# Graded expert schedule: places after the first twelve alternate between high-count and low-count ranks, with the room table, the place-to-rank table and the one-hot order matrix rebuilt to match

A Trainium2 kernel in raw Bass, reviewed for correctness before it was run.

## The reference

~~~python
import numpy as np
import jax
import jax.numpy as jnp
def _softmax(x, axis=-1):
    return jax.nn.softmax(x, axis=axis)
def _gelu(x):
    return jax.nn.gelu(x, approximate=True)
def _silu(x):
    return jax.nn.silu(x)
def _sigmoid(x):
    return jax.nn.sigmoid(x)
def _layernorm(x, axis=-1, eps=1e-05):
    m = jnp.mean(x, axis=axis, keepdims=True)
    v = jnp.var(x, axis=axis, keepdims=True)
    return (x - m) / jnp.sqrt(v + eps)
def _scatter_add(tgt, idx, src, axis=0):
    return tgt.at[idx].add(src)
def _segment_sum(src, seg, n):
    return jax.ops.segment_sum(src, seg, n)
kernel_name = 'mk_seq_preln_d1_jaxref_r8_daf3a8'
def setup_inputs(seed: int=0):
    np.random.seed(seed)
    _w = jnp.asarray
    def _L0_attn_setup():
        import jax, jax.numpy as jnp
        import numpy as np
        D_MODEL = 256
        N_HEADS = 16
        HEAD_DIM = D_MODEL // N_HEADS
        WINDOW = 32
        G = 16
        LN_EPS = 1e-05
        def _sparse_mask(T, dtype=jnp.float32):
            i = jnp.arange(T)[:, None]
            j = jnp.arange(T)[None, :]
            band = (j <= i) & (j >= i - WINDOW + 1)
            neg = jnp.array(-jnp.inf, dtype)
            mask = jnp.full((G + T, G + T), neg, dtype)
            mask = mask.at[:G, :].set(0.0)
            mask = mask.at[:, :G].set(0.0)
            mask = mask.at[G:, G:].set(jnp.where(band, jnp.array(0.0, dtype), neg))
            return mask
        key = jax.random.key(seed)
        ks = jax.random.split(key, 6)
        B, T, D = (2, 256, D_MODEL)
        s = 1.0 / np.sqrt(D)
        return {'x': jax.random.normal(ks[0], (B, T, D), jnp.float32), 'global_tokens': jax.random.normal(ks[1], (1, G, D), jnp.float32) * 0.02, 'ln_scale': jnp.ones((D,), jnp.float32), 'ln_bias': jnp.zeros((D,), jnp.float32), 'Wq': jax.random.normal(ks[2], (D, D), jnp.float32) * s, 'Wk': jax.random.normal(ks[3], (D, D), jnp.float32) * s, 'Wv': jax.random.normal(ks[4], (D, D), jnp.float32) * s, 'Wo': jax.random.normal(ks[5], (D, D), jnp.float32) * s}
    _L0_attn_in = _L0_attn_setup()
    def _L0_ffn_setup():
        import jax, jax.numpy as jnp
        import numpy as np
        TOP_K = 6
        CAP_FACTOR = 2
        def _shared_swiglu(x, wg, wu, wd):
            return jax.nn.silu(x @ wg.T) * (x @ wu.T) @ wd.T
        key = jax.random.key(seed)
        ks = jax.random.split(key, 8)
        B, S, D, E, F, FS = (4, 256, 256, 64, 176, 352)
        scale = jnp.float32(0.02)
        return {'hidden_states': jax.random.normal(ks[0], (B, S, D), jnp.float32), 'gate_w': jax.random.normal(ks[1], (E, D), jnp.float32) * scale, 'w_gate': jax.random.normal(ks[2], (E, F, D), jnp.float32) * scale, 'w_up': jax.random.normal(ks[3], (E, F, D), jnp.float32) * scale, 'w_down': jax.random.normal(ks[4], (E, D, F), jnp.float32) * scale, 'sh_gate': jax.random.normal(ks[5], (FS, D), jnp.float32) * scale, 'sh_up': jax.random.normal(ks[6], (FS, D), jnp.float32) * scale, 'sh_down': jax.random.normal(ks[7], (D, FS), jnp.float32) * scale}
    _L0_ffn_in = _L0_ffn_setup()
    _d = {'L0_attn_x': _L0_attn_in['x'], 'L0_attn_global_tokens': _L0_attn_in['global_tokens'], 'L0_attn_ln_scale': _L0_attn_in['ln_scale'], 'L0_attn_ln_bias': _L0_attn_in['ln_bias'], 'L0_attn_Wq': _L0_attn_in['Wq'], 'L0_attn_Wk': _L0_attn_in['Wk'], 'L0_attn_Wv': _L0_attn_in['Wv'], 'L0_attn_Wo': _L0_attn_in['Wo'], 'L0_ffn_gate_w': _L0_ffn_in['gate_w'], 'L0_ffn_w_gate': _L0_ffn_in['w_gate'], 'L0_ffn_w_up': _L0_ffn_in['w_up'], 'L0_ffn_w_down': _L0_ffn_in['w_down'], 'L0_ffn_sh_gate': _L0_ffn_in['sh_gate'], 'L0_ffn_sh_up': _L0_ffn_in['sh_up'], 'L0_ffn_sh_down': _L0_ffn_in['sh_down']}
    _x0 = _d['L0_attn_x']
    _d['L0_attn_x'] = jax.random.normal(jax.random.fold_in(jax.random.key(seed), 1), (1, 2048, 256), dtype=_x0.dtype)
    del _x0
    return _d
def reference(L0_attn_x, L0_attn_global_tokens, L0_attn_ln_scale, L0_attn_ln_bias, L0_attn_Wq, L0_attn_Wk, L0_attn_Wv, L0_attn_Wo, L0_ffn_gate_w, L0_ffn_w_gate, L0_ffn_w_up, L0_ffn_w_down, L0_ffn_sh_gate, L0_ffn_sh_up, L0_ffn_sh_down):
    def _L0_attn_ref(x, global_tokens, ln_scale, ln_bias, Wq, Wk, Wv, Wo):
        import jax, jax.numpy as jnp
        import numpy as np
        D_MODEL = 256
        N_HEADS = 16
        HEAD_DIM = D_MODEL // N_HEADS
        WINDOW = 32
        G = 16
        LN_EPS = 1e-05
        def _sparse_mask(T, dtype=jnp.float32):
            i = jnp.arange(T)[:, None]
            j = jnp.arange(T)[None, :]
            band = (j <= i) & (j >= i - WINDOW + 1)
            neg = jnp.array(-jnp.inf, dtype)
            mask = jnp.full((G + T, G + T), neg, dtype)
            mask = mask.at[:G, :].set(0.0)
            mask = mask.at[:, :G].set(0.0)
            mask = mask.at[G:, G:].set(jnp.where(band, jnp.array(0.0, dtype), neg))
            return mask
        B, T, D = x.shape
        residual = x
        mu = jnp.mean(x, axis=-1, keepdims=True)
        var = jnp.mean(jnp.square(x - mu), axis=-1, keepdims=True)
        xn = (x - mu) * jax.lax.rsqrt(var + LN_EPS) * ln_scale + ln_bias
        g = jnp.broadcast_to(global_tokens, (B, G, D))
        xg = jnp.concatenate([g, xn], axis=1)
        def proj(W):
            return (xg @ W.T).reshape(B, G + T, N_HEADS, HEAD_DIM)
        Q, K, V = (proj(Wq), proj(Wk), proj(Wv))
        scale = HEAD_DIM ** (-0.5)
        scores = jnp.einsum('bqhd,bkhd->bhqk', Q, K) * scale
        scores = scores + _sparse_mask(T, scores.dtype)[None, None]
        attn = jax.nn.softmax(scores, axis=-1)
        out = jnp.einsum('bhqk,bkhd->bqhd', attn, V).reshape(B, G + T, D)
        out = out[:, G:] @ Wo.T
        return out + residual
    def _L0_ffn_ref(hidden_states, gate_w, w_gate, w_up, w_down, sh_gate, sh_up, sh_down):
        import jax, jax.numpy as jnp
        import numpy as np
        TOP_K = 6
        CAP_FACTOR = 2
        def _shared_swiglu(x, wg, wu, wd):
            return jax.nn.silu(x @ wg.T) * (x @ wu.T) @ wd.T
        B, S, D = hidden_states.shape
        E = gate_w.shape[0]
        x = hidden_states.reshape(-1, D)
        N = x.shape[0]
        A = N * TOP_K
        C = CAP_FACTOR * ((A + E - 1) // E)
        scores = jax.nn.softmax(x @ gate_w.T, axis=-1)
        topk_w, topk_idx = jax.lax.top_k(scores, TOP_K)
        topk_w = topk_w / (topk_w.sum(-1, keepdims=True) + 1e-20)
        flat_e = topk_idx.reshape(-1)
        flat_w = topk_w.reshape(-1)
        order = jnp.argsort(flat_e)
        se = flat_e[order]
        st = order // TOP_K
        sw = flat_w[order]
        counts = jnp.bincount(flat_e, length=E)
        offsets = jnp.cumsum(counts) - counts
        pos = jnp.arange(A) - offsets[se]
        valid = pos < C
        pos_c = jnp.minimum(pos, C - 1)
        buf = jnp.zeros((E, C, D), x.dtype).at[se, pos_c].add(jnp.where(valid[:, None], x[st], jnp.zeros((), x.dtype)))
        g = jnp.einsum('ecd,efd->ecf', buf, w_gate)
        u = jnp.einsum('ecd,efd->ecf', buf, w_up)
        eo = jnp.einsum('ecf,edf->ecd', jax.nn.silu(g) * u, w_down)
        gathered = eo[se, pos_c] * (sw * valid.astype(sw.dtype))[:, None]
        y = jnp.zeros_like(x).at[st].add(gathered).reshape(B, S, D)
        return y + _shared_swiglu(hidden_states, sh_gate, sh_up, sh_down)
    x = L0_attn_x
    x = x + _L0_attn_ref(_layernorm(x, axis=-1), L0_attn_global_tokens, L0_attn_ln_scale, L0_attn_ln_bias, L0_attn_Wq, L0_attn_Wk, L0_attn_Wv, L0_attn_Wo)
    x = x + _L0_ffn_ref(_layernorm(x, axis=-1), L0_ffn_gate_w, L0_ffn_w_gate, L0_ffn_w_up, L0_ffn_w_down, L0_ffn_sh_gate, L0_ffn_sh_up, L0_ffn_sh_down)
    return x
_drawn_inputs = setup_inputs
def setup_inputs(seed=0):
    import zlib
    import numpy as np
    out = dict(_drawn_inputs(seed))
    spreads = {'L0_attn_ln_scale': (1.0, 0.2), 'L0_attn_ln_bias': (0.0, 0.1)}
    factors = {'L0_attn_global_tokens': 26.376,
     'L0_ffn_gate_w': 8.0,
     'L0_ffn_w_gate': 8.0,
     'L0_ffn_w_up': 8.0,
     'L0_ffn_w_down': 8.0,
     'L0_ffn_sh_gate': 5.791,
     'L0_ffn_sh_up': 5.729,
     'L0_ffn_sh_down': 5.73}
    for name, (base, spread) in spreads.items():
        noise = np.random.default_rng([zlib.crc32(name.encode()), seed]).standard_normal(out[name].shape)
        drawn = base * np.exp(spread * noise) if base else spread * noise
        out[name] = jnp.asarray(drawn.astype(out[name].dtype))
    for name, factor in factors.items():
        out[name] = (out[name] * factor).astype(out[name].dtype)
    return out
~~~

## The kernel before

This version passed the check below.

Parts that the change does not touch are left out, as marked.

~~~python
from contextlib import ExitStack
import concourse.bass as bass
from concourse import mybir
F32 = mybir.dt.float32
BF16 = mybir.dt.bfloat16
I32 = mybir.dt.int32
U32 = mybir.dt.uint32
ALU = mybir.AluOpType
ACT = mybir.ActivationFunctionType
AX = mybir.AxisListType
P = 128
T, D = 2048, 256
NT = T // P
DC = D // P
H, HD, G, WIN = 16, 16, 16, 32
BLK = 64
NB = P // BLK
WK = WIN + BLK
NK = WK + G
RG = 4
NJ = H // RG
HV = HD + 1
EX, TOPK, F, FS = 64, 6, 176, 352
CAP = 2 * ((T * TOPK + EX - 1) // EX)
MAIN = 256
TPE = CAP // P
FT = F - P
W1C = 2 * P + 64 + FT
META = D
ROW = 272
ZW = 2176
ZN = EX * P * ROW // (P * ZW)
LN_EPS = 1e-5
SM_SCALE = float(HD) ** -0.5
NEG = -1e30
BIG = 1 << 15
UN = 4
FC = 3
NL = 2
NTL = 4
NPAIR = (NT - NL - NTL) // 2
NTP = NTL // 2
NQ = NT // 4
WARM = (10, 3, 2)
PIECES = ((0, 1), (1, 3), (4, 4), (8, 4), (12, 4))
NORMED = (0, 1, NQ, 2 * NQ)
BY_DVE = range(2, 6)
FSP = FC * P
AHEAD = 12
LEVELS = ((1, 128), (2, 124), (2, 116), (6, 108), (7, 104), (7, 100), (7, 96), (7, 92), (3, 88), (5, 84), (5, 80))
HALF = [P] * AHEAD + [h for n, h in LEVELS for _ in range(n)]
KEY = 1 << 18
WSLOT = 2 * W1C + 2 * D
class Step:
    def __init__(self, off, i=None, coef=0):
        self.off, self.i, self.coef = off, i, coef
    def __add__(self, n):
        return Step(self.off + n, self.i, self.coef)
    def __sub__(self, n):
        return self + -n
    def times(self, per, n=0):
        const = per * self.off + n
        return const if self.i is None else self.i * (per * self.coef) + const
    def turn(self, per, n=0, ring=UN):
        const = per * (self.off // ring) + n
        return const if self.i is None else self.i * (per * self.coef // ring) + const
    @property
    def slot(self):
        return self.off % UN
    @property
    def odd(self):
        return self.off % 2
    def first(self, n=1):
        return self.i is None and self.off < n
def build(nc, x, glob, ln_s, ln_b, wq, wk, wv, wo, gate, w1, w2, shg, shu, shd, out):
    rows = nc.dram_tensor("expert_rows", (EX * CAP, ROW), F32, kind="Internal").ap()
    acc_a = nc.dram_tensor("acc_a", (T, D), F32, kind="Internal").ap()
    acc_b = nc.dram_tensor("acc_b", (T, D), F32, kind="Internal").ap()
    with ExitStack() as ctx:
        def sb(name, shape, dt=F32):
            return ctx.enter_context(nc.sbuf_tensor(name, shape, dt))
        def sem(name):
            return ctx.enter_context(nc.semaphore(name))
        def sem2(name, n=2):
            return [sem(f"{name}{j}") for j in range(n)]
        PS = ctx.enter_context(nc.psum_tensor("PS", [P, 8, 512], F32))
        passed = sem("passed")
        def hold(e, sm, value):
            e.wait_ge(sm, value)
            if not isinstance(value, int):
                e.sem_inc(passed, 1)
        ident = sb("ident", [P, P])
        tri = sb("tri", [P, P], BF16)
        ones = sb("ones", [P, P], BF16)
        mask = sb("mask", [P, NB, NK])
        parity = sb("parity", [P, 2])
        iota_e = sb("iota_e", [P, EX])
        token1 = sb("token1", [P, NT])
        lns = sb("lns", [P, 2, DC])
# ... lines 100 to 105 left out
        XN = sb("XN", [P, 2, D])
# ... lines 107 to 116 left out
        stats3 = sb("stats3", [P, 6])
        mv3 = sb("mv3", [P, 2])
        rstd3 = sb("rstd3", [P, 1])
        veps = sb("veps", [P, 1])
        power = sb("power", [P, NT])
        xnT = sb("xnT", [P, 2, DC, P])
        QT = sb("QT", [P, 2, DC, NB, 2, BLK])
        KW = sb("KW", [P, 2, DC, NB, NK])
        VS = sb("VS", [P, UN, H, HV])
        VW = sb("VW", [P, UN, NB, H, HV])
        SMX = sb("SMX", [P, NT * D])
        SM = SMX[:, 0:2 * H * NK].rearrange("p (t h k) -> p t h k", t=2, h=H)
        XA = SMX[:, :].rearrange("p (t d) -> p t d", t=NT)
        smax = sb("smax", [P, 2, H])
        PT = sb("PT", [P, RG, NJ, P])
        rden = sb("rden", [P, H])
        AO = sb("AO", [P, 2, D])
        AOT = sb("AOT", [P, 2, DC, P])
        X1 = sb("X1", [P, NT, D])
        XR = sb("XR", [P, UN, ROW])
        X2T = sb("X2T", [P, NT, DC, P])
        gmax = sb("gmax", [P, 1])
        gexp = sb("gexp", [P, EX])
        gsum = sb("gsum", [P, 1])
        etop = sb("etop", [P, TOPK])
        esum = sb("esum", [P, 1])
        wsum = sb("wsum", [P, 1])
        winv = sb("winv", [P, 1])
        top = sb("top", [P, 8])
        topi = sb("topi", [P, 8], U32)
        hot = sb("hot", [P, 2, TOPK, EX], BF16)
        half = sb("half", [P, TOPK // 2, EX], BF16)
        hotp = sb("hotp", [P, TOPK, EX])
        M = sb("M", [P, 2, EX], BF16)
        Macc = sb("Macc", [P, EX], BF16)
        place = sb("place", [P, TOPK])
        over = sb("over", [P, TOPK])
        slotf = sb("slotf", [P, TOPK])
        slot = sb("slot", [P, UN, TOPK], I32)
        expert_col = sb("expert_col", [EX, P])
        tie = sb("tie", [EX, EX])
        room = sb("room", [1, EX])
        count_e = sb("count_e", [EX, 1])
        diag = sb("diag", [EX, EX])
        key_row = sb("key_row", [EX, EX])
        key_col = sb("key_col", [EX, 1])
        above = sb("above", [EX, EX])
        rank = sb("rank", [EX, 1])
        at_rank = sb("at_rank", [EX, EX])
        by_rank = sb("by_rank", [P, EX])
        ids = sb("ids", [1, EX], I32)
        excess = sb("excess", [1, EX])
        most = sb("most", [1, 1])
        spill = sb("spill", [1, 1])
        crowded = sb("crowded", [1, 1], I32)
        TH = sb("TH", [P, FC, P])
        SG1 = sb("SG1", [P, FC, P])
        SH = sb("SH", [P, FC, P])
        TH2 = sb("TH2", [P, FC, 2 * P])
        SG2 = sb("SG2", [P, FC, 2 * P])
        SH2 = sb("SH2", [P, FC, 2 * P])
        W1 = sb("W1", [P, UN, DC, W1C])
        W2 = sb("W2", [P, UN, 2, D])
        XG = sb("XG", [P, UN, 2, ROW])
        XET = sb("XET", [P, 2, DC, MAIN])
        hit = sb("hit", [P, 2, TOPK])
        wsel = sb("wsel", [P, UN, 2])
        lost = sb("lost", [P, 2])
        dest = sb("dest", [P, UN, 2], I32)
        SL = sb("SL", [P, 2, 2, MAIN])
        HE = sb("HE", [P, 2, 2, MAIN])
        YE = sb("YE", [P, UN, 2, D])
        zero = sb("zero", [P, ZW])
        XB = sb("XB", [P, NT, D])
        XB_flat = XB[:, :, :].rearrange("p t d -> p (t d)")
        VW_flat = VW[:, :, :, :, :].rearrange("p u n h v -> p (u n h v)")
        lent = [(XB_flat, k) for k in range(3)] + [(zero[:, :], 0)] + [(SMX[:, :], k) for k in range(3)] + [(VW_flat, 0)]
        def w1_home(j):
            if j < UN:
                return W1[:, j]
            flat, k = lent[j - UN]
            return flat[:, k * WSLOT:k * WSLOT + 2 * W1C].rearrange("p (c n) -> p c n", c=DC)
        def w2_home(j):
            if j < UN:
                return W2[:, j]
# ... lines 202 to 236 left out
        cnt_done, order_const = sem("cnt_done"), sem("order_const")
        rank_ready, order_done, order_ready = sem("rank_ready"), sem("order_done"), sem("order_ready")
        routed = sem("routed")
        g_done, u_done = sem("g_done"), sem("u_done")
# ... lines 241 to 281 left out
        LB, LP, LC, LD, LE, LF = 1, 2, 3, 4, 5, 6
# ... lines 283 to 297 left out
        def pair_home(p):
            return (SG2, 6) if p in (NPAIR - 1, NPAIR + 1) else (SH2, 7)
        def vw_all(b):
            return 48 * (b // UN + 1) - (16 if b % UN == 0 else 0)
        def in_flight(engine, step, even):
            if not even:
# ... lines 304 to 319 left out
        def has(e, end):
            return e.i is not None or 0 <= e.off < end
        def even_half(e):
            return P
        def graded_half(e):
            return HALF[e.off]
        def moved(half):
            return (half + 15) // 16 * 16
        def home(e):
            return e.off % AHEAD
        def adds_before(e, nt):
            return e.turn(32) if nt == 2 else e.turn(16, 16 * EX // UN)
        def sums_before(e, nt):
            return e.times(2) if nt == 2 else e.times(1, EX)
        def quarter(v, q):
            return v[0:T, :].rearrange("(p t) d -> p t d", p=P)[:, q * NQ:(q + 1) * NQ, :]
        def held(v, q):
            return v[:, q * NQ:(q + 1) * NQ, :]
        TAIL = (4, 7)
        NE = 3
# ... lines 340 to 345 left out
        def _(sp):
# ... lines 347 to 435 left out
            with sp.Else():
                for p in range(EX - UN):
                    sp.wait_ge(et_done, p + 1)
                    sp.wait_ge(idx_ready, p + 1)
                    n = p + UN
                    expert_rows(n if n < AHEAD else expert(n), n % UN, 0, 2, HALF[n])
                    if p + AHEAD < EX:
                        sp.wait_ge(dn_done, p + 1)
# ... lines 444 to 455 left out
        def _(pe):
            def warm(n):
                for _ in range(n):
                    pe.matmul(PS[0:WK, 5, 0:P], ident[:, 0:WK], ident[:, :], start=True, stop=True)
            pe.wait_ge(ident_ready, 1)
            warm(WARM[0])
# ... lines 462 to 473 left out
            def queries_keys(a, e1):
                if a > 0:
                    pe.wait_ge(qk_evac, a)
                else:
                    pe.wait_ge(wq_loaded, 16)
                pe.wait_ge(xt_evac, a + 1)
# ... lines 480 to 487 left out
            def step(s):
                a, b1, b2, c, d1, d2, e1, e2 = (s - k for k in (0, LB, LP, LC, LD, LE, LE, LF))
                if live(b1):
                    pe.wait_ge(qk_evac, b1 + 1)
                    if b1 == 0:
                        pe.wait_ge(glob_evac, 1)
                    else:
                        pe.wait_ge(s_read, RG * b1)
                    if b1 > 1:
                        pe.wait_ge(pt_evac, RG * (b1 - 1))
                    for half in range(2):
                        for k in range(DC):
                            for w in range(NB):
                                for g in (2 * half, 2 * half + 1):
                                    r = slice(32 * g, 32 * g + 32)
                                    mm = pe.matmul(S_ps[:, g, NB * k + w, :],
                                                   QT[r, b1 % 2, k, w].rearrange("p e q -> p (e q)"),
                                                   KW[r, b1 % 2, k, w, :], start=True, stop=True)
                        mm.then_inc(s_done, 1)
                if live(d1):
# ... lines 508 to 516 left out
                if live(a):
                    if a in BY_DVE:
                        pe.wait_ge(xn_by_dve, a - BY_DVE.start + 1)
                    else:
                        pe.wait_ge(xn_ready, a + 1 - (len(BY_DVE) if a >= BY_DVE.stop else 0))
                    if c >= 0:
                        pe.wait_ge(ao_ready, c + 1)
                    if a == 0:
                        pe.wait_ge(ident_ready, 1)
                    else:
                        pe.wait_ge(xt_evac, a)
                    for k in range(DC):
# ... lines 529 to 566 left out
                if live(b2):
                    transposes(0)
                    transposes(1)
                if live(a) or live(c):
                    if a > 0:
                        pe.wait_ge(v_evac, min(a, NT))
# ... lines 573 to 580 left out
                if live(c):
# ... lines 582 to 584 left out
                    for k in range(DC):
                        mm = pe.matmul(WO_ps, AOT[:, c % 2, k, :], wo_s[:, k, :], start=(k == 0), stop=(k == DC - 1))
                if live(a) or live(c):
                    mm.then_inc(vo_done, 1)
                if a == 0:
# ... lines 590 to 597 left out
                if live(d2):
                    pe.wait_ge(m_ready, d2 + 1)
                    if d2 > 0:
                        pe.wait_ge(macc_ready, d2)
                    pe.matmul(pos_ps, tri[:, :], M[:, d2 % 2, :], start=True, stop=False)
                    pe.matmul(pos_ps, ones[:, :], Macc[:, :], start=False, stop=True).then_inc(pos_done, 1)
                if live(b2):
                    transposes(2)
# ... lines 606 to 618 left out
                if live(b2):
# ... lines 620 to 625 left out
                    for n in range(RG):
                        pe.wait_ge(pt_evac, RG * b2 + n + 1)
                        for k in range(DC):
                            for e in range(2):
                                h = 8 * k + 2 * n + e
                                for q in range(NB):
                                    mm = pe.matmul(O_ps[q * BLK:(q + 1) * BLK, h, :],
                                                   PT[0:NK, n, NB * k + q, e * BLK:(e + 1) * BLK],
                                                   VW[0:NK, b2 % UN, q, h, :], start=True, stop=True)
                        mm.then_inc(pv_done, 1)
            def pair_gate(p):
                b = NL + 2 * p
                if p == 0:
                    pe.wait_ge(pt_evac, RG * NT)
                else:
                    pe.wait_ge(sg2_ready, 2 * min(p, NPAIR))
                    if p > NPAIR:
# ... lines 643 to 659 left out
            def pair_down(p):
                pe.wait_ge(sh2_ready, 2 * p + 2)
                if p == NPAIR - 1:
                    pe.wait_ge(pos_read, NT)
                else:
                    pe.wait_ge(sh_add, NL + 2 * min(p, NPAIR))
                hid, ps = pair_home(p)
# ... lines 667 to 673 left out
            B = NT - 1
            def placed(d2):
# ... lines 676 to 679 left out
                pe.matmul(last_pos_ps, tri[:, :], M[:, d2 % 2, :], start=True, stop=False)
                pe.matmul(last_pos_ps, ones[:, :], Macc[:, :], start=False, stop=True).then_inc(pos_done, 1)
            def rows_turned(d1):
                pe.wait_ge(x2_ready, d1 + 1)
# ... lines 684 to 755 left out
            for p in range(3, NPAIR):
                if p == 3:
                    pe.wait_ge(macc_ready, NT)
                    pe.wait_ge(gexp_ready, NT)
                    pe.wait_ge(topi_ready, NT)
                    pe.matmul(cnt_ps, ones[:, :], Macc[:, :], start=True, stop=True).then_inc(cnt_done, 1)
                if p == 4:
                    pe.wait_ge(rank_ready, 1)
                    pe.wait_ge(x2t_evac, NT)
                    pe.matmul(order_ps, expert_col[:, :], at_rank[:, :], start=True, stop=True)
                    pe.matmul(sorted_ps, count_e[:, :], at_rank[:, :], start=True, stop=True).then_inc(order_done, 1)
                pair_gate(p)
                pair_up(p, pair_halves())
# ... lines 769 to 772 left out
            def experts(nt, end, half):
# ... lines 774 to 783 left out
                def hidden(e):
# ... lines 785 to 797 left out
                    mm.then_inc(gt_done, 1)
                def down(e):
                    j, q, h = home(e), e.odd, half(e)
                    pe.wait_ge(h_ready, e.times(2, 2))
# ... lines 802 to 806 left out
                    for t in range(nt):
                        pe.matmul(PS[0:h, 5 + t, c], HE[:, q, 0, t * h:(t + 1) * h], W2S[j][:, 0, :], start=True, stop=False)
                    for t in range(nt):
                        r = slice(64 * t, 64 * t + FT)
                        mm = pe.matmul(PS[0:h, 5 + t, c], HE[r, q, 1, t * h:(t + 1) * h], W2S[j][r, 1, :],
                                       start=False, stop=True)
                    mm.then_inc(dn_done, 1)
                def step(e):
                    if has(e + 1, end):
                        hidden(e + 1)
                    if has(e + 2, end):
                        rows_t(e + 2)
                    down(e)
                if nt == 1:
                    rows_t(Step(EX))
# ... lines 822 to 846 left out
        def _(act):
# ... lines 848 to 854 left out
            def normalise(a):
                if a in NORMED or a == BY_DVE.stop:
                    act.wait_ge(norm_ready, normed(a))
                if a >= 2:
# ... lines 859 to 881 left out
            def queries_keys(a):
# ... lines 883 to 887 left out
                if a == 0:
                    act.copy(KW[:, 0, :, 0, 0:WIN], KW[:, 1, :, 1, WK - WIN:WK])
                else:
                    act.wait_ge(qk_evac, a)
                    act.copy(KW[:, a % 2, :, 0, 0:WIN], KW[:, 1 - a % 2, :, 1, WK - WIN:WK])
# ... lines 893 to 967 left out
            B = NT - 1
# ... lines 969 to 1055 left out
        def _(dve):
# ... lines 1057 to 1063 left out
            class Chain:
                def __init__(self, sem, s, per, base=0):
                    self.sem, self.s, self.per, self.n, self.base = sem, s, per, 0, base
                def __call__(self, ins, held=False):
                    self.n += 1
                    ins.then_inc(self.sem, 1)
                    value = self.s.times(self.per, self.base + self.n)
                    if held:
                        hold(dve, self.sem, value)
                    else:
                        dve.wait_ge(self.sem, value)
                def end(self):
# ... lines 1076 to 1110 left out
            def residual(c):
# ... lines 1112 to 1120 left out
                link(dve.bn_aggr(mv3[:, :], stats3[:, :]))
                dve.tensor_scalar(veps[:, :], mv3[:, 1:2], LN_EPS, None, ALU.add).then_inc(var_ready, 1)
            def weights(d2):
                wts = XR[:, d2 % UN, META + TOPK:META + 2 * TOPK]
# ... lines 1125 to 1127 left out
                link(dve.reciprocal(winv[:, :], wsum[:, :]))
                dve.tensor_scalar(wts, etop[:, :], winv[:, 0:1], None, ALU.mult).then_inc(wts_ready, 1)
            def marks(d2, ps=pos_ps):
                dve.wait_ge(pos_done, d2 + 1)
                signal(dve.tensor_tensor(hotp[:, :, :], hot[:, d2 % 2],
                                         ps.unsqueeze(1).broadcast_to([P, TOPK, EX]), ALU.mult), pos_read, d2 + 1)
            def choice(d1):
# ... lines 1135 to 1137 left out
                link(dve.max(top[:, :], gate_ps))
                dve.tensor_scalar(gmax[:, :], top[:, 0:1], -1.0, None, ALU.mult).then_inc(gmax_ready, 1)
                signal(dve.max_index(topi[:, :], top[:, :], gate_ps), topi_ready, d1 + 1)
            def slots(d2):
                link(dve.tensor_reduce(place[:, :], hotp[:, :, :], AX.X, ALU.add))
                link(dve.tensor_scalar(over[:, :], place[:, :], float(CAP - 1), float(BIG), ALU.is_gt, ALU.mult))
                link(dve.scalar_tensor_tensor(out=slotf[:, :], in0=XR[:, d2 % UN, META:META + TOPK], scalar=float(CAP),
                                              in1=place[:, :], op0=ALU.mult, op1=ALU.add))
                if d2 >= UN:
                    dve.wait_ge(slot_stored[d2 % UN], 96 * (d2 // UN))
                signal(dve.tensor_tensor(slot[:, d2 % UN, :], slotf[:, :], over[:, :], ALU.add), slot_ready, d2 + 1)
            def lists(d1):
# ... lines 1150 to 1153 left out
                n = TOPK // 2
                link(dve.tensor_tensor(hot[:, d1 % 2], iota_e[:, :].unsqueeze(1).broadcast_to([P, TOPK, EX]),
                                       idx.unsqueeze(2).broadcast_to([P, TOPK, EX]), ALU.is_equal))
                link(dve.tensor_tensor(half[:, :, :], hot[:, d1 % 2, 0:n, :], hot[:, d1 % 2, n:2 * n, :], ALU.add))
                link(dve.tensor_tensor(half[:, 0, :], half[:, 0, :], half[:, 1, :], ALU.add))
# ... lines 1159 to 1173 left out
            def step(s):
                b1, b2, c, d1, d2, e1, e2 = (s - k for k in (LB, LP, LC, LD, LE, LE, LF))
                if live(b1):
                    if b1 == 0:
                        dve.wait_ge(mask_ready, 1)
                        mk = mask[:, :, :].unsqueeze(1).broadcast_to([P, DC, NB, NK])
                    else:
                        mk = mask[:, 1, :].unsqueeze(1).broadcast_to([P, NJ, NK])
                    for g in range(RG):
# ... lines 1183 to 1196 left out
                if live(b1):
                    for k in range(2):
# ... lines 1199 to 1201 left out
                        h = slice(8 * k, 8 * k + 8)
                        dve.tensor_reduce(smax[:, b1 % 2, h], SM[:, b1 % 2, h, :], AX.X, ALU.max, negate=True)\
                           .then_inc(max_ready, 1)
                if live(b1) and b1 + 2 in BY_DVE:
# ... lines 1206 to 1270 left out
            B = NT - 1
            weights(B - 3)
            marks(B - 3, last_pos_ps)
            slots(B - 3)
            residual(B - 1)
            choice(B - 2)
            lists(B - 2)
            attended(B)
            rows(B - 1)
            weights(B - 2)
            marks(B - 2, last_pos_ps)
            slots(B - 2)
            pair_product(0)
            residual(B)
            choice(B - 1)
            lists(B - 1)
            pair_hidden(0)
            rows(B)
            weights(B - 1)
            marks(B - 1, last_pos_ps)
            slots(B - 1)
            pair_product(1)
            pair_hidden(1)
            choice(B)
            lists(B)
            pair_add(0)
            weights(B)
            marks(B, last_pos_ps)
            slots(B)
            pair_product(2)
            pair_hidden(2)
            pair_add(1)
            def ranks():
                eye = ident[0:EX, 0:EX]
                dve.wait_ge(cnt_done, 1)
                dve.wait_ge(order_const, 1)
                link(dve.tensor_tensor(diag[:, :], cnt_ps[0:EX, :], eye, ALU.mult))
                link(dve.tensor_reduce(count_e[:, :], diag[:, :], AX.X, ALU.add))
                link(dve.scalar_tensor_tensor(out=key_row[:, :], in0=cnt_ps[0:EX, :], scalar=float(EX), in1=tie[:, :],
                                              op0=ALU.mult, op1=ALU.add))
                link(dve.tensor_tensor(diag[:, :], key_row[:, :], eye, ALU.mult))
                link(dve.tensor_reduce(key_col[:, :], diag[:, :], AX.X, ALU.add))
                link(dve.tensor_scalar(above[:, :], key_row[:, :], key_col[:, 0:1], None, ALU.is_gt))
                link(dve.tensor_reduce(rank[:, :], above[:, :], AX.X, ALU.add))
                dve.tensor_scalar(at_rank[:, :], iota_e[0:EX, :], rank[:, 0:1], None, ALU.is_equal).then_inc(rank_ready, 1)
            def order():
                dve.wait_ge(order_done, 1)
                link(dve.tensor_tensor(excess[:, :], sorted_ps, room[:, :], ALU.subtract))
                link(dve.tensor_reduce(most[:, :], excess[:, :], AX.X, ALU.max))
                link(dve.tensor_scalar(spill[:, :], most[:, :], 0.0, None, ALU.max))
                link(dve.tensor_copy(crowded[:, :], spill[:, :]))
                link(dve.tensor_copy(ids[:, :], order_ps[0:1, :]))
                dve.tensor_copy(by_rank[:, :], order_ps).then_inc(order_ready, 1)
            for p in range(3, NPAIR):
                if p == 3:
                    ranks()
                if p == 4:
                    order()
                pair_product(p)
                pair_hidden(p)
                if p < NPAIR - 1:
                    pair_add(p - 1)
            dve.wait_ge(order_ready, 1)
            full = dve.value_load(crowded[0:1, 0:1], min_val=0, max_val=T)
            def experts(nt, end, half):
                def choices(e):
                    h = moved(half(e))
                    j = e.slot
                    link = Chain(dve_e, e, NE)
                    dve.wait_ge(xg_loaded[j], e.turn(16, 16))
                    if not e.first(UN):
                        dve.wait_ge(y_stored[j], adds_before(e, nt))
                    idx, wts = (XG[0:h, j, 0:nt, META + k * TOPK:META + (k + 1) * TOPK] for k in range(2))
                    token = XG[0:h, j, 0:nt, META + 2 * TOPK]
                    hh = hit[0:h, 0:nt, :]
                    which = e if nt == 2 else e - EX
                    link(dve.scalar_tensor_tensor(out=hh, in0=idx, scalar=by_rank[0:h, bass.ds(which.times(1), 1)], in1=wts,
                                                  op0=ALU.is_equal, op1=ALU.mult))
                    link(dve.tensor_reduce(wsel[0:h, j, 0:nt], hh, AX.X, ALU.add))
                    link(dve.tensor_scalar(lost[0:h, 0:nt], token, 0.0, float(BIG), ALU.is_equal, ALU.mult))
                    dve.scalar_tensor_tensor(out=dest[0:h, j, 0:nt], in0=lost[0:h, 0:nt], scalar=-1.0, in1=token,
                                             op0=ALU.add, op1=ALU.add).then_inc(idx_ready, 1)
                    link.end()
                def rows_t(e):
                    n = nt * half(e)
                    dve.wait_ge(et_done, e.times(1, 1))
                    if not e.first(2):
# ... lines 1358 to 1375 left out
                def step(e):
# ... lines 1377 to 1380 left out
                    if has(e + 1, end):
                        tail_products(e + 1)
                        choices(e + 1)
                first = Step(0 if nt == 2 else EX)
                rows_t(first)
                rows_t(first + 1)
# ... lines 1387 to 1392 left out
                if nt == 1:
                    rest_in_flight(dve, step)
                else:
                    in_flight(dve, step, half is even_half)
            with dve.If(full > 0):
# ... lines 1398 to 1431 left out
        def _(pool):
# ... lines 1433 to 1438 left out
            link(pool.memset(ident[:, :], 0.0))
            pool.affine_select(out=ident[:, :], in_=ident[:, :], compare_op=ALU.not_equal, fill=1.0, base=0,
                               pattern=[[-1, P]], channel_multiplier=1).then_inc(ident_ready, 1)
            pool.iota(iota_e[:, :], pattern=[[1, EX]], base=0, channel_multiplier=0, allow_small_or_imprecise_dtypes=True)
            pool.iota(token1[:, :], pattern=[[1, NT]], base=1, channel_multiplier=NT,
                      allow_small_or_imprecise_dtypes=True).then_inc(init_done, 1)
            def norms(first, n):
                r = slice(first, first + n)
                mean, var, p = mv1[:, r, 0], mv1[:, r, 1], power[:, 0:n]
                pool.wait_ge(var1_ready, first + n)
                link(pool.tensor_scalar(vt1[:, r], var, 1.0 + LN_EPS, LN_EPS * LN_EPS, ALU.mult, ALU.add))
                pool.tensor_scalar(neg1[:, r], mean, -1.0, None, ALU.mult)
                link(pool.tensor_tensor(scale1[:, r], vt1[:, r], p, ALU.pow))
                pool.tensor_tensor(shift1[:, r], neg1[:, r], scale1[:, r], ALU.mult).then_inc(norm_ready, 1)
            def residual_norms(first, n):
                r = slice(first, first + n)
                var, p = mv1[:, r, 1], power[:, 0:n]
                link(pool.tensor_scalar(rt2[:, r], var, LN_EPS, None, ALU.add))
                link(pool.tensor_tensor(rt1[:, r], rt2[:, r], p, ALU.pow))
                pool.tensor_tensor(res_shift[:, r], neg1[:, r], rt1[:, r], ALU.mult)
                pool.tensor_scalar(res_scale[:, r], rt1[:, r], 1.0, None, ALU.add).then_inc(res_ready, 1)
            norms(0, 1)
            pool.memset(tri[:, :], 1.0)
            link(pool.memset(mask[:, :, :], 0.0))
            for e in range(2):
                mk = mask[e * BLK:(e + 1) * BLK, :, 0:WK]
                link(pool.affine_select(out=mk, in_=mk, compare_op=ALU.is_gt, fill=NEG, base=0,
                                        pattern=[[0, NB], [1, WK]], channel_multiplier=-1))
                link(pool.affine_select(out=mk, in_=mk, compare_op=ALU.is_ge, fill=NEG, base=WIN,
                                        pattern=[[0, NB], [-1, WK]], channel_multiplier=1))
            pool.memset(mask[:, 0, 0:WIN], NEG).then_inc(mask_ready, 1)
            norms(1, NQ - 1)
            link(pool.affine_select(out=tri[:, :], in_=tri[:, :], compare_op=ALU.is_gt, fill=0.0, base=0,
                                    pattern=[[1, P]], channel_multiplier=-1))
            pool.wait_ge(zero_ready, 1)
            pool.wait_ge(wq_loaded, 16)
            pool.wait_ge(wog_loaded, 16 * 2)
            for k in range(ZN):
                zero_piece(pool, 0, k).then_inc(tile_zeroed[0], 16)
            norms(NQ, NQ)
            norms(2 * NQ, 2 * NQ)
            residual_norms(0, NQ)
            residual_norms(NQ, NT - NQ)
            for k in range(ZN):
                zero_piece(pool, 1, k).then_inc(tile_zeroed[1], 16)
            def order_constants():
                pool.iota(expert_col[:, :], pattern=[[0, P]], base=0, channel_multiplier=1, allow_small_or_imprecise_dtypes=True)
                link(pool.iota(tie[:, 0:AHEAD], pattern=[[-1, AHEAD]], base=AHEAD, channel_multiplier=0,
                               allow_small_or_imprecise_dtypes=True))
                pool.tensor_scalar(tie[:, 0:AHEAD], tie[:, 0:AHEAD], float(KEY), None, ALU.mult)
                first = 0
                for n, h in ((AHEAD, P),) + LEVELS:
                    pool.memset(room[:, first:first + n], 2.0 * h)
                    first += n
                pool.iota(tie[:, AHEAD:EX], pattern=[[-1, EX - AHEAD]], base=EX - 1 - AHEAD, channel_multiplier=0,
                          allow_small_or_imprecise_dtypes=True).then_inc(order_const, 1)
            def step(s):
                b1, c, d1, d2 = s - LB, s - LC, s - LD, s - LE
                def root(c):
                    pool.wait_ge(var_ready, c + 1)
                    if c > 0:
                        pool.wait_ge(x2_ready, c)
                    pool.tensor_tensor(rstd3[:, :], veps[:, :], power[:, 0:1], ALU.pow).then_inc(rstd_ready, 1)
                if live(c) and c < NT - 1:
                    root(c)
                if s == LF + 3:
                    order_constants()
                if c * 2 in range(ZN):
                    for k in (2 * c, 2 * c + 1):
                        zero_piece(pool, 2, k).then_inc(tile_zeroed[2], 16)
                if live(d1):
                    if d1 >= UN:
                        pool.wait_ge(slot_stored[d1 % UN], 96 * (d1 // UN))
                    pool.tensor_copy(XR[:, d1 % UN, META + 2 * TOPK:META + 2 * TOPK + 1], token1[:, d1:d1 + 1])\
                        .then_inc(token_ready, 1)
                if live(d2):
                    pool.wait_ge(pos_done, d2 + 1)
                    pool.wait_ge(m_ready, d2 + 1)
                    if d2 > 0:
                        pool.wait_ge(macc_ready, d2)
                    pool.tensor_tensor(Macc[:, :], Macc[:, :], M[:, d2 % 2, :], ALU.add).then_inc(macc_ready, 1)
                    if d2 < TPE:
                        pool.wait_ge(tile_zeroed[d2], 16 * ZN)
                    pool.wait_ge(slot_ready, d2 + 1)
                    pool.wait_ge(wts_ready, d2 + 1)
                    pool.wait_ge(token_ready, d2 + 1)
                    if live(b1):
                        pool.wait_ge(s_done, 2 * (b1 + 1))
                    elif b1 == NT + 1:
                        pool.wait_ge(pv_done, RG * NT)
                    for k in range(TOPK):
                        if c == NT - 1 and k == TOPK // 2:
                            root(c)
                        pool.indirect_dma_start(rows, bass.IndirectOffsetOnAxis(ap=slot[:, d2 % UN, k:k + 1], axis=0),
                                                XR[:, d2 % UN, :], None, bounds_check=EX * CAP - 1,
                                                oob_is_err=False).then_inc(slot_stored[d2 % UN], 16)
            steps(step)
# ... lines 1536 to 1540 left out
            def added(e, target, nt, h):
                for t in range(nt):
                    hold(pool, y_ready, sums_before(e, nt) + (t + 1))
                    pool.indirect_dma_start(target, bass.IndirectOffsetOnAxis(ap=dest[0:h, e.slot, t:t + 1], axis=0),
                                            YE[0:h, e.slot, t, :], None, bounds_check=T - 1, oob_is_err=False,
                                            compute_op=ALU.add).then_inc(y_stored[e.slot], 16)
            def main(e, h):
                hold(pool, idx_ready, e.times(1, 1))
                if not e.first(2):
                    before = e - 2
                    hold(pool, y_stored[before.slot], before.turn(32, 32))
                added(e, acc_b if e.odd else acc_a, 2, h)
            def main_even(e):
                main(e, P)
            def main_graded(e):
                main(e, moved(HALF[e.off]))
            def rest(e):
                hold(pool, idx_ready, e.times(1, 1))
# ... lines 1559 to 1575 left out
            def add_b(q):
                x1, xb = (v[:, q * NQ:(q + 1) * NQ, :] for v in (X1, XB))
                pool.wait_ge(b_in[q], 16)
                if q == 2:
                    pool.wait_ge(a2_added, 1)
                else:
                    pool.wait_ge(a_added, q + 1)
                pool.tensor_tensor(x1, x1, xb, ALU.add).then_inc(sum_ready[q], 1)
# ... lines 1584 to 1586 left out
            with pool.If(full > 0):
                in_flight(pool, main_even, True)
                for j in range(UN):
                    pool.wait_ge(y_stored[j], 32 * EX // UN)
# ... lines 1591 to 1605 left out
def kernel(**inputs):
# ... lines 1607 to 1629 left out
    for name, v in data:
        v = _np.ascontiguousarray(v)
        arrays[f"in_{name}"] = v
        args.append(nc.dram_tensor(f"in_{name}", v.shape, _mybir.dt.from_np(v.dtype), kind="ExternalInput").ap())
    args.append(nc.dram_tensor("out", (T, D), F32, kind="ExternalOutput").ap())
# ... lines 1635 to 1638 left out
~~~

## The change

The first twelve experts keep their fixed places. After them, the schedule takes the fullest remaining expert, then the emptiest, and so on inwards, so that large and small row counts alternate instead of falling steadily. `rank_of` maps a place to a rank, `HALF` and `room` are laid out by place, and a new `rank_at` row replaces the plain iota when `at_rank` is formed. The two matmuls that follow then deliver expert ids and counts in place order, and their consumers stay as they were.

~~~diff
--- before.py
+++ after.py
@@ -47,9 +47,13 @@
 BY_DVE = range(2, 6)
 FSP = FC * P
 AHEAD = 12
 LEVELS = ((1, 128), (2, 124), (2, 116), (6, 108), (7, 104), (7, 100), (7, 96), (7, 92), (3, 88), (5, 84), (5, 80))
-HALF = [P] * AHEAD + [h for n, h in LEVELS for _ in range(n)]
+BY_RANK = [P] * AHEAD + [h for n, h in LEVELS for _ in range(n)]
+def rank_of(place):
+    j = place - AHEAD
+    return place if j < 0 else EX - 1 - j // 2 if j % 2 else AHEAD + j // 2
+HALF = [BY_RANK[rank_of(p)] for p in range(EX)]
 KEY = 1 << 18
 WSLOT = 2 * W1C + 2 * D
 class Step:
     def __init__(self, off, i=None, coef=0):
@@ -155,8 +159,9 @@
         slot = sb("slot", [P, UN, TOPK], I32)
         expert_col = sb("expert_col", [EX, P])
         tie = sb("tie", [EX, EX])
         room = sb("room", [1, EX])
+        rank_at = sb("rank_at", [EX, EX])
         count_e = sb("count_e", [EX, 1])
         diag = sb("diag", [EX, EX])
         key_row = sb("key_row", [EX, EX])
         key_col = sb("key_col", [EX, 1])
@@ -1311,9 +1316,9 @@
                 link(dve.tensor_tensor(diag[:, :], key_row[:, :], eye, ALU.mult))
                 link(dve.tensor_reduce(key_col[:, :], diag[:, :], AX.X, ALU.add))
                 link(dve.tensor_scalar(above[:, :], key_row[:, :], key_col[:, 0:1], None, ALU.is_gt))
                 link(dve.tensor_reduce(rank[:, :], above[:, :], AX.X, ALU.add))
-                dve.tensor_scalar(at_rank[:, :], iota_e[0:EX, :], rank[:, 0:1], None, ALU.is_equal).then_inc(rank_ready, 1)
+                dve.tensor_scalar(at_rank[:, :], rank_at[:, :], rank[:, 0:1], None, ALU.is_equal).then_inc(rank_ready, 1)
             def order():
                 dve.wait_ge(order_done, 1)
                 link(dve.tensor_tensor(excess[:, :], sorted_ps, room[:, :], ALU.subtract))
                 link(dve.tensor_reduce(most[:, :], excess[:, :], AX.X, ALU.max))
@@ -1485,12 +1490,21 @@
                 pool.iota(expert_col[:, :], pattern=[[0, P]], base=0, channel_multiplier=1, allow_small_or_imprecise_dtypes=True)
                 link(pool.iota(tie[:, 0:AHEAD], pattern=[[-1, AHEAD]], base=AHEAD, channel_multiplier=0,
                                allow_small_or_imprecise_dtypes=True))
                 pool.tensor_scalar(tie[:, 0:AHEAD], tie[:, 0:AHEAD], float(KEY), None, ALU.mult)
-                first = 0
-                for n, h in ((AHEAD, P),) + LEVELS:
-                    pool.memset(room[:, first:first + n], 2.0 * h)
-                    first += n
+                big, small = (room[:, AHEAD:EX].rearrange("p (i t) -> p t i", t=2)[:, t] for t in range(2))
+                n = (EX - AHEAD) // 2
+                pool.memset(room[:, 0:AHEAD], 2.0 * P)
+                for i in range(n):
+                    if i == 0 or BY_RANK[AHEAD + i] != BY_RANK[AHEAD + i - 1]:
+                        pool.memset(big[:, i:n], 2.0 * BY_RANK[AHEAD + i])
+                    if i == 0 or BY_RANK[EX - 1 - i] != BY_RANK[EX - i]:
+                        pool.memset(small[:, i:n], 2.0 * BY_RANK[EX - 1 - i])
+                pool.iota(rank_at[:, 0:AHEAD], pattern=[[1, AHEAD]], base=0, channel_multiplier=0,
+                          allow_small_or_imprecise_dtypes=True)
+                up, down = (rank_at[:, AHEAD:EX].rearrange("p (i t) -> p t i", t=2)[:, t] for t in range(2))
+                pool.iota(up, pattern=[[1, n]], base=AHEAD, channel_multiplier=0, allow_small_or_imprecise_dtypes=True)
+                pool.iota(down, pattern=[[-1, n]], base=EX - 1, channel_multiplier=0, allow_small_or_imprecise_dtypes=True)
                 pool.iota(tie[:, AHEAD:EX], pattern=[[-1, EX - AHEAD]], base=EX - 1 - AHEAD, channel_multiplier=0,
                           allow_small_or_imprecise_dtypes=True).then_inc(order_const, 1)
             def step(s):
                 b1, c, d1, d2 = s - LB, s - LC, s - LD, s - LE
~~~

## The check

The check is the build for the chip, then a run in the instruction-level simulator with its race detector on. The run must end, and the outputs must be finite and agree with the reference within bounds. The ways it can end:

A. it passes
B. a data race: two accesses to the same memory (SBUF, PSUM or DRAM) that nothing orders, a PSUM bank conflict among them
C. a semaphore race: a wait that different increments can meet, or an increment or clear that is not ordered with a wait and can change what the wait sees
D. deadlock or hang: instructions wait on each other for ever, whether the build finds the cycle, the simulator stops, or the run times out
E. NaN or inf turns up in an output or on the way
F. wrong values: finite, but they differ from the reference by more than the check allows
G. a read of memory that was never written or still holds another tile's data, or an access out of bounds
H. the build refuses the kernel: no space, an operand or instruction that the hardware rules do not allow, or a check of the builder such as low-precision accumulation
I. the chip stops the program with an error

## The review, before the run

**Permutation.** For `j = place - 12`, even `j` gives rank `12 + j//2` (12..37) and odd `j` gives `63 - j//2` (63..38). Together with 0..11 this is a permutation of 64. `LEVELS` counts sum to 52, so `BY_RANK` has 64 entries.

**Device tables.** `up` writes 12+i at columns 12+2i and `down` writes 63-i at 13+2i, with n = 26; this equals `rank_of`. All values are small integers, exact in F32. Ranks stay unique, because `tie` and `KEY` are untouched.

**Room.** The `big` memsets start at i = 0, 1, 3, 5, 11, 18, 25 with twice 128, 124, 116, 108, 104, 100, 96. The `small` ones start at 0, 5, 10, 13, 20 with twice 80, 84, 88, 92, 96. In program order the result is `room[p] = 2*HALF[p]`. Each expert keeps the limit its rank had, so `full` comes out as before. `BY_RANK[EX - i]` is only evaluated for i >= 1, so it stays in range.

**Order of the tables.** The final `tie` iota still carries `.then_inc(order_const, 1)`. `ranks()` does `dve.wait_ge(order_const, 1)` before it reads anything. The new writes come earlier on Pool, as the old unlinked room memsets did. `rank_at` has no earlier reader or writer. The number of `link` calls on Pool and DVE is unchanged.

**Matmuls and consumers.** `at_rank[e, place]` is still one-hot per column, so `order_ps` gives ids by place and `sorted_ps` counts by place. `ids`, `by_rank`, `room` and `HALF` therefore all use place as their index.

**Sizes that now rise.** Even places fall 128..96 and odd places rise 80..96, so ring slots 1 and 3 grow.
- `YE` rows from `half` up to `moved(half)` are stale. All four slots were filled at 128 rows by places 0..11, so they are finite, as at the former 124-row places.
- Rows past an expert's count should carry token 0, get `BIG` from `lost`, and fall outside `bounds_check=T - 1`. This rests on the row loader, which is not shown and was already needed before.
- `choices` writes `dest` over `moved(half)` rows, the extent Pool then uses.
- `HE` is read with the current expert's own h. Neighbours of different size already occurred at every level boundary.
- Slot reuse is gated by `et_done`, `idx_ready`, `dn_done` and `y_stored`, whose counts do not depend on h.

**Deadlock and semaphores.** There are no new waits or semaphores. The loop lengths and the odd/even choice of `acc_a` or `acc_b` are unchanged.

**Build.** `rank_at` adds 256 bytes per partition. The visible buffers plus plausible sizes for the hidden ones come to about 207 kB. The Trainium skill's SBUF page gives roughly 208 KiB usable (212,992 bytes), so a few kB remain. The stride-2 views of `room` and `rank_at` are ordinary free-dimension patterns, and each iota pattern count equals its view's 26 elements.

**Least trusted place.** `pool.memset(big[:, i:n], ...)` and `pool.memset(small[:, i:n], ...)` overwrite the tails of earlier memsets on the same engine with no link between them. The old loop wrote disjoint pieces.

Elsewhere the kernel links Pool read-after-write pairs, for example `link(pool.tensor_scalar(vt1...))` before `scale1`, so program order does not cover reads. Here nothing reads between the writes; it is purely write after write, in order, on partition 0, which a single Pool core serves. The GPSIMD page of the Trainium skill warns about reads of another core's partitions, which is not this case. PE's `warm` loop shows unlinked repeated writes accepted on that engine, though PE may be treated specially. A detector that demands a semaphore for any same-engine overlap would report a race here.

Chances: A 0.60, B 0.28, C 0.01, D 0.02, E 0.01, F 0.03, G 0.01, H 0.03, I 0.01.

Forecast: A

## The result

The version failed with a data race.

~~~text
RaceCondition: Single-core race (core 0)
WRITE(room) without proper synchronization with prior op WRITE(room) which is Pool instruction #111, but this WRITE is only synchronized with Pool instructions through #108.
Prior Instruction I-15704 :  PL Memset out=[dt.float32@room_set+12:[[64, 1], [2, 26]]] mode=Const constant=1132462080 
Current Instruction I-15706 :  PL Memset out=[dt.float32@room_set+14:[[64, 1], [2, 25]]] mode=Const constant=1131937792 
~~~

## The repair

A later version passed the same check. Against the failing version:

~~~diff
--- before.py
+++ after.py
@@ -1,10 +1,11 @@
 from contextlib import ExitStack
+from itertools import groupby
 import concourse.bass as bass
 from concourse import mybir
 F32 = mybir.dt.float32
 BF16 = mybir.dt.bfloat16
 I32 = mybir.dt.int32
 U32 = mybir.dt.uint32
 ALU = mybir.AluOpType
 ACT = mybir.ActivationFunctionType
 AX = mybir.AxisListType
@@ -1488,23 +1489,24 @@
                 zero_piece(pool, 1, k).then_inc(tile_zeroed[1], 16)
             def order_constants():
                 pool.iota(expert_col[:, :], pattern=[[0, P]], base=0, channel_multiplier=1, allow_small_or_imprecise_dtypes=True)
                 link(pool.iota(tie[:, 0:AHEAD], pattern=[[-1, AHEAD]], base=AHEAD, channel_multiplier=0,
                                allow_small_or_imprecise_dtypes=True))
                 pool.tensor_scalar(tie[:, 0:AHEAD], tie[:, 0:AHEAD], float(KEY), None, ALU.mult)
                 big, small = (room[:, AHEAD:EX].rearrange("p (i t) -> p t i", t=2)[:, t] for t in range(2))
                 n = (EX - AHEAD) // 2
                 pool.memset(room[:, 0:AHEAD], 2.0 * P)
-                for i in range(n):
-                    if i == 0 or BY_RANK[AHEAD + i] != BY_RANK[AHEAD + i - 1]:
-                        pool.memset(big[:, i:n], 2.0 * BY_RANK[AHEAD + i])
-                    if i == 0 or BY_RANK[EX - 1 - i] != BY_RANK[EX - i]:
-                        pool.memset(small[:, i:n], 2.0 * BY_RANK[EX - 1 - i])
+                for places, halves in ((big, BY_RANK[AHEAD:AHEAD + n]), (small, BY_RANK[AHEAD + n:][::-1])):
+                    first = 0
+                    for h, run in groupby(halves):
+                        last = first + len(list(run))
+                        pool.memset(places[:, first:last], 2.0 * h)
+                        first = last
                 pool.iota(rank_at[:, 0:AHEAD], pattern=[[1, AHEAD]], base=0, channel_multiplier=0,
                           allow_small_or_imprecise_dtypes=True)
                 up, down = (rank_at[:, AHEAD:EX].rearrange("p (i t) -> p t i", t=2)[:, t] for t in range(2))
                 pool.iota(up, pattern=[[1, n]], base=AHEAD, channel_multiplier=0, allow_small_or_imprecise_dtypes=True)
                 pool.iota(down, pattern=[[-1, n]], base=EX - 1, channel_multiplier=0, allow_small_or_imprecise_dtypes=True)
                 pool.iota(tie[:, AHEAD:EX], pattern=[[-1, EX - AHEAD]], base=EX - 1 - AHEAD, channel_multiplier=0,
                           allow_small_or_imprecise_dtypes=True).then_inc(order_const, 1)
             def step(s):
                 b1, c, d1, d2 = s - LB, s - LC, s - LD, s - LE
~~~

## Which parts matter

Each of these was run through the same check:

- only the part of the repair at lines 2 to 2 (from `import concourse.bass as bass`) of the failing version: failed with a data race, as before

## Why

The fault is in the loop that fills `room` in `order_constants`. Each memset runs to the end of its view: `pool.memset(big[:, i:n], 2.0 * BY_RANK[AHEAD + i])`, and likewise for `small`. Each later piece therefore overwrites the tail of the earlier one in the same view, and no `link` or wait stands between the two.

The message fits the first two `big` memsets exactly. At i = 0, `BY_RANK[12]` is 128, so the memset writes 256.0 to 26 elements at step 2 from column 12. In the tool text this is `room_set+12:[[64, 1], [2, 26]]` with constant 1132462080, which is 0x43800000, or 256.0. At i = 0 the loop also emits the first `small` memset.

At i = 1, `BY_RANK[13]` is 124, which differs from 128. The loop writes 248.0 to 25 elements from column 14. The tool shows `room_set+14:[[64, 1], [2, 25]]` with constant 1131937792, which is 0x43780000, or 248.0. Those 25 elements all lie inside the first write.

The sync numbers fit as well. The last `link` before the loop is on the iota of `tie[:, 0:AHEAD]`. After it come the in-place `pool.tensor_scalar` on `tie`, the memset of `room[:, 0:AHEAD]` and the first `big` memset. If the iota is Pool instruction #108, these are #109, #110 and #111. The message says the current write is synchronised only through #108 and conflicts with #111. The body of `link` is left out, so this count is an inference, but every number agrees.

The same pattern recurs at every later boundary: `big` starts at i = 0, 1, 3, 5, 11, 18, 25 and `small` at 0, 5, 10, 13, 20. The tool printed the first conflict only. The `small` memset at i = 0 lies between the two named instructions in code order. It shares the column range with `big` but none of its elements, and it is not named.

The repair replaces the loop. `groupby(halves)` yields runs, and `pool.memset(places[:, first:last], 2.0 * h)` writes each run once, with `first = last` starting the next. For `big` the run lengths are 1, 2, 2, 6, 7, 7, 1, which add up to 26. For `small` they are 5, 5, 3, 7, 6, also 26. The final contents of `room` are those the failing version meant to leave, and no element is written twice. This is a cure: the conflicting pair of writes no longer exists, so no two of these fills have to be ordered against each other.

The import of `groupby` is needed by the new loop but removes nothing by itself. With that line alone the check failed with a data race as before. The permutation, `rank_at`, `HALF` and the one-hot matrix are unchanged by the repair, and the repaired version passed with them.

Wrapping the overlapping memsets in `link` should also order them, at the price of a wait for each; this was not run. Whether the values in the failing version would have been wrong is not shown, because the run stopped at the race.

## On a chip

Harm on a chip is not shown: `room` has one partition, and the Trainium skill's "GPSIMD Engine Reference" says each Q7 core starts its next instruction once it has finished its share of the last, so one core makes both writes in sequence. That page does not say that the first write has landed by then, so the order is likely but not guaranteed by anything shown. If an older `big` value did survive, `room` would be too large there and `spill` could miss a crowded expert.

## The review in hindsight

The review named the cause and the exact lines as its least trusted place, and gave B a chance of 0.28, but forecast A. The step that went wrong is the weight put on "Here nothing reads between the writes; it is purely write after write, in order, on partition 0". That describes the code correctly, but nothing shown supported the forecast's reliance on issue order on Pool satisfying the race detector for two writes.

The support offered was weak. "PE's `warm` loop shows unlinked repeated writes accepted on that engine" concerns another engine, as the review itself conceded. The remark that the old loop wrote disjoint pieces was correct. It should have counted heavily, because the earlier pass then said nothing about overlapping unlinked memsets on Pool.

Pool code nearer the change pointed the other way. In the `mask` set-up, the last `affine_select` on `mk` is wrapped in `link` before `pool.memset(mask[:, 0, 0:WIN], NEG)`. A memset reads nothing, so that link orders an overwrite and not a read of the earlier result. Seeing that the kernel links even there, and that the visible Pool overwrites in the earlier version all have a link or a semaphore wait in between, would have favoured B.

The arithmetic on the start indices, the values and the permutation was right.

## What to carry to other kernels

When a fill by disjoint pieces is rewritten as a fill from each boundary to the end, every later piece overlaps an earlier one, and here the race detector counted two unsynchronised overlapping writes on Pool as a race although nothing reads between them. Work out the element ranges of consecutive writes to one buffer and ask which wait separates those that overlap. Prefer pieces that touch each element once, which need no wait between them when one engine writes them on the same partitions of one SBUF buffer; the reader must still be ordered after all of them. What the check accepts on one engine need not be accepted on another.
